# A change to a kernel

A Trainium2 kernel in raw Bass. Each change is traced through the code before it is run; then its result is given, and at the end why.

## The inputs

From the reference program:

~~~python
kernel_name = 'mk_prb_d1_jaxref_r4_87b623'
~~~

The reference program's inputs, by name, type and shape:

~~~text
L0_attn_x: float32 [16, 512, 256]
L0_attn_Wq: float32 [256, 256]
L0_attn_bq: float32 [256]
L0_attn_Wk: float32 [256, 256]
L0_attn_bk: float32 [256]
L0_attn_Wv: float32 [256, 256]
L0_attn_bv: float32 [256]
L0_attn_Wo: float32 [256, 256]
L0_attn_bo: float32 [256]
L0_ffn_gate_w: float32 [8, 256]
L0_ffn_beta: float32 [8]
L0_ffn_gate_proj_w: float32 [8, 256, 512]
L0_ffn_up_proj_w: float32 [8, 256, 512]
L0_ffn_down_proj_w: float32 [8, 512, 256]
L0_ffn_shared_gate_w: float32 [1, 256, 512]
L0_ffn_shared_up_w: float32 [1, 256, 512]
L0_ffn_shared_down_w: float32 [1, 512, 256]
~~~

## The kernel

This version passes the check below. Parts that the changes do not touch are left out, as marked.

~~~python
from contextlib import ExitStack
import concourse.bass as bass
from concourse import mybir
F32 = mybir.dt.float32
F32R = mybir.dt.float32r
BF16 = mybir.dt.bfloat16
F16 = mybir.dt.float16
U32 = mybir.dt.uint32
I32 = mybir.dt.int32
ALU = mybir.AluOpType
ACT = mybir.ActivationFunctionType
AX = mybir.AxisListType
ds = bass.ds
P = 128
# ... lines 15 to 19 left out
def moe_attention_layer(nc, x, wq_t, wk_t, wv_t, wo_t, bq, bk, bv, bo, gate_t, beta,
                        gate_w, up_w, down_w, sh_gate, sh_up, sh_down, out):
    B, S, D = x.shape
    E = gate_w.shape[0]
# ... lines 24 to 26 left out
    T = S // P
# ... lines 28 to 33 left out
    BLK = S
    NBLK = (2 * B * S + E * (BLK - 1)) // BLK
    ROWS = NBLK * BLK
    HALF = BLK // 2
    NPAIR = (2 * B * S // HALF - E) // 2
    NSOLO = (2 * B * S + E * (HALF - 1)) // HALF - 2 * NPAIR
    NRUN = NPAIR + NSOLO
    NBARE = 2 * NBLK - 2 * NPAIR - NSOLO
    NLIST = NRUN + NBARE
# ... lines 43 to 49 stand in the diff
    ctx = ExitStack()
    with ctx:
        def sb(name, shape, dt):
            return ctx.enter_context(nc.sbuf_tensor(name, shape, dt))
        def sem(name):
            return ctx.enter_context(nc.semaphore(name))
# ... lines 56 to 73 left out
        before = sb("before", [P, P], BF16)
        ones = sb("ones", [P, P], BF16)
        mask = sb("mask", [P, 2 * P], F32)
        wo = split_take(2, KD, D)
        beta_sb = sb("beta_sb", [P, E], F32)
        bqk = sb("bqk", [P, 2, KD], F32)
        bo_sb = sb("bo_sb", [P, D], F32)
# ... lines 81 to 89 stand in the diff
        s_const = sem("constants_ready")
# ... lines 91 to 94 left out
        def hold(eng, semaphore, value):
            eng.wait_ge(semaphore, value)
            eng.sem_inc(s_passed, 1)
        def after(eng, semaphore, value):
            if not (isinstance(value, int) and value <= 0):
                eng.wait_ge(semaphore, value)
        def hold_after(eng, semaphore, value):
            if not (isinstance(value, int) and value <= 0):
                hold(eng, semaphore, value)
        def is_first(b):
            return isinstance(b, int) and b == 0
        def projected(eng):
            eng.drain().then_inc(s_proj, 1)
            eng.wait_ge(s_proj, 4)
# ... lines 109 to 117 left out
        FOUR = 4
        L = D + E
        plain_take = layout(plain_arena, PLAIN_WORDS)
# ... lines 121 to 124 left out
        in_col = plain_take(2, T * NC).bitcast(F16).rearrange("p v (n w) -> p v n w", n=2 * T)
        apart = plain_take(2, NC)
        order_t = plain_take(NC)
# ... lines 128 to 132 left out
        steps_f = plain_take(NC)
        order_f = plain_take(NC)
        slot_at = plain_take(T * 2)
        slot_pc = plain_take(2, T * 2)
        col_at = plain_take(2, T * 2)
        within = plain_take(FOUR * T)
        within_neg = plain_take(FOUR * T)
# ... lines 140 to 145 left out
        place = plain_take(T, E)
# ... lines 147 to 159 left out
        column = plain_take(1)
# ... lines 161 to 172 left out
        listed_at = plain_take(2)
# ... lines 174 to 179 stand in the diff
        wvg = split_take(2, KD, L)
        p_xt = split_take(ROW_SLOTS, 2, KD, S)
        p_qk = split_take(2, 2, 2, KD, S)
        member = sb("member", [P, T, E], BF16)
# ... lines 184 to 192 left out
        halves_used = sb("halves_used", [P, 2], BF16)
        s_x = [sem(f"p_x_loaded{u}") for u in range(ROW_SLOTS)]
        s_wqk = sem("p_wqk_loaded")
        s_wvg = sem("p_wv_gate_loaded")
# ... lines 197 to 202 stand in the diff
        s_whi = sem("p_weights_hi")
# ... lines 204 to 224 left out
        p_ps = sem("p_place_steps")
# ... lines 226 to 236 stand in the diff
        p_hu = sem("p_halves_used_known")
# ... lines 238 to 243 left out
        LN, RT, RUN_STEPS = 9, 24, 8
# ... lines 245 to 259 left out
        def store_qk(sp, b, v, which=(0, 1)):
# ... lines 261 to 267 left out
        def p_sync(sp):
# ... lines 269 to 276 left out
            sp.dma_start(wvg_raw[:, :, 0:D], wv_t.rearrange("(k p) n -> p k n", p=P)).then_inc(s_wvg, 16)
            sp.dma_start(wvg_raw[:, :, D:L], gate_t.rearrange("(k p) e -> p k e", p=P)).then_inc(s_wvg, 16)
# ... lines 279 to 286 left out
            def turn(t, r, q):
# ... lines 288 to 295 left out
                if b is not None:
                    v = u % 2
                    sp.wait_ge(p_vb, T * b + T)
# ... lines 299 to 304 stand in the diff
            pool.wait_ge(s_pz, 1)
            pool.affine_select(out=ident[:, :], in_=ident[:, :], compare_op=ALU.not_equal, fill=1.0,
                               base=0, pattern=[[-1, P]], channel_multiplier=1).then_inc(s_const, 1)
            pool.memset(order_f[:, :], 0.0).then_inc(s_oz, 1)
            pool.iota(steps_i[:, 0:E], [[1, E]], base=0, channel_multiplier=0).then_inc(s_iota, 1)
            pool.iota(steps_i[:, E:2 * E], [[0, E]], base=0, channel_multiplier=1).then_inc(s_iota, 1)
            pool.iota(steps_i[:, 2 * E:2 * E + NC], [[1, NC]], base=0, channel_multiplier=0).then_inc(s_iota, 1)
            pool.memset(before[:, :], 1.0).then_inc(s_pz, 1)
# ... lines 313 to 332 left out
            for b in range(B):
                v = b % 2
                flat = slot[:, b * T:(b + 1) * T, :].rearrange("p t k -> p (t k)")
# ... lines 336 to 342 stand in the diff
                then(pool.tensor_scalar(slot_pc[:, 1, :], slot_pc[:, 1, :], ROUND, None, ALU.add))
                then(pool.tensor_scalar(col_at[:, v, :], slot_pc[:, 1, :], -ROUND, None, ALU.add))
# ... lines 345 to 355 stand in the diff
                pe.wait_ge(p_xnr, b + 1)
                after(pe, p_xlo, b)
                after(pe, p_rd, b - 2)
                after(pe, p_or, b - 2)
# ... lines 360 to 378 left out
            def prefix(b):
                pe.wait_ge(p_mb, b + 1)
                pe.wait_ge(p_xlo, min(b + 3, B) if isinstance(b, int) else b + 3)
                pe.matmul(psum[:, 0, 0:T * E], before[:, :], member[:, :, :].rearrange("p a e -> p (a e)"),
                          start=True, stop=False, skip_group_check=True)
                for a in range(T):
                    last = pe.matmul(
                        psum[:, 0, (a + 1) * E:(T + 1) * E].rearrange("p (n e) -> p n e", e=E), ones[:, :],
                        member[:, a:a + 1, :].to_broadcast([P, T - a, E]), start=False, stop=(a == T - 1),
                        skip_group_check=True)
# ... lines 389 to 395 stand in the diff
                for n in range(2 * T):
                    last = pe.matmul(psum[:, 1, 0:NC], in_row[:, v, n, :], in_col[:, v, n, :],
# ... lines 398 to 412 left out
            def turn(t, r, q):
                old_b, old_u, _ = at(t, r, q, -2)
                done_b, _, _ = at(t, r, q, -1)
                b, u, _ = at(t, r, q, 0)
                next_b, next_u, _ = at(t, r, q, 1)
# ... lines 418 to 441 left out
            pe.sem_inc(p_om, 2)
# ... lines 443 to 450 left out
        def p_scalar(act):
            def root(g):
                w = len(GROUPS[g]) * T
                act.wait_ge(p_ln, LN * g + 3)
                act.activation(part[:, 9, 0:w], part[:, 4, 0:w], ACT.Sqrt, bias=eps[:, 0:1]).then_inc(p_root, 1)
            def normalise(b, u, n):
# ... lines 457 to 461 left out
                for a in range(T):
                    last = act.activation(p_xn[:, v, a, :], p_x[:, u, a, :], ACT.Identity,
                                          bias=shifted[:, g % 2, k * T + a:k * T + a + 1],
                                          scale=rstd[:, g % 2, k * T + a:k * T + a + 1])
# ... lines 466 to 469 left out
            def rows_hi(b, u):
                act.wait_ge(p_tr, b + 1)
                for c in range(KD):
                    act.activation(p_xt[:, u, 0, c, :], psum[:, c, :], ACT.Identity,
                                   accum_out=xsum[:, c, ds(b, 1)]).then_inc(p_xhi, 1)
            def proj_hi(b, u, n, k):
                v = u % 2
                if k == 0:
                    after(act, p_qst[v], 64 * pairs(u, n))
                for m in range(KD):
# ... lines 480 to 494 stand in the diff
                if tiles[0] == 0:
                    after(act, p_vst[v], 16 * pairs(u, n))
                    after(act, p_at, b - 1)
                for a in tiles:
                    act.wait_ge(p_vm, T * b + a + 1)
                    act.copy(p_v[:, v, a, :], psum[:, 6 + a % 2, 0:L]).then_inc(p_vb, 1)
# ... lines 501 to 508 stand in the diff
                    proj_hi(*old, 0)
# ... lines 510 to 513 left out
                if old[0] is not None:
                    proj_hi(*old, 1)
# ... lines 516 to 523 stand in the diff
                    act.wait_ge(s_wqk, 32)
                    for n in range(2):
                        act.copy(wqk[:, 0, n, :, :].rearrange("p k n -> p (k n)"), wqk_raw[:, n, :]).then_inc(s_whi, 1)
                    act.wait_ge(s_wvg, 32)
                    act.copy(wvg[:, 0, :, :], wvg_raw[:, :, :]).then_inc(s_whi, 1)
            act.wait_ge(s_const, 1)
            over_turns(turn)
        def p_vector(dve):
# ... lines 532 to 545 left out
            def variance(g):
                w = len(GROUPS[g]) * T
                then, _ = chain(p_ln, LN, g)
# ... lines 549 to 599 left out
            def allot(b):
                then, k = chain(p_rt, RT, b)
                k[0] = 14
                wide = lambda row: row[:, :].unsqueeze(1).to_broadcast([P, T, E])
# ... lines 604 to 607 left out
                dve.tensor_tensor(place[:, :, :], sums[:, 0:T, :], wide(fill), ALU.add).then_inc(p_rd, 1)
# ... lines 609 to 627 left out
                dve.tensor_copy(slot[:, ds(b * T, T), :], slot_f[:, :, :]).then_inc(p_at, 1)
# ... lines 629 to 641 left out
            def token_places(b):
                g = b // FOUR
                here = order_f[:, :] if g == 0 else order_g[:, g - 1, :]
                dve.wait_ge(p_om, b + 3)
                dve.wait_ge(p_or, b + 1)
                if g > 0 and b % FOUR == 0:
                    dve.tensor_copy(here, psum[:, 1, 0:NC]).then_inc(p_or, 1)
                else:
# ... lines 650 to 659 stand in the diff
                    dve.tensor_tensor(wqk[:, 1, n, :, :].rearrange("p k n -> p (k n)"), wqk_raw[:, n, :],
# ... lines 661 to 665 left out
            def first_state():
                then, _ = chain(p_first, 10, 0)
# ... lines 668 to 679 left out
                then(dve.tensor_scalar(within[:, :], steps_f[:, 0:FOUR * T], float(P), 1.0, ALU.mult, ALU.add))
                then(dve.tensor_scalar(within[:, :], within[:, :], column[:, 0:1], None, ALU.add))
# ... lines 682 to 687 stand in the diff
            def block_use():
# ... lines 689 to 703 left out
            def run_places():
# ... lines 705 to 735 left out
                for h in range(2):
                    at = NPAIR + h * (NSOLO + NBARE)
                    last = dve.tensor_scalar(in_list[:, at:at + NSOLO + NBARE], steps_one[:, 0:NSOLO + NBARE],
                                             listed_at[:, h:h + 1], None, ALU.is_equal)
                then(last)
                assert k[0] == RUN_STEPS
# ... lines 742 to 755 stand in the diff
                                ).then_inc(p_own, 1)
            def turn(t, r, q):
                ahead, later, next_, done, old = (at(t, r, q, k) for k in (3, 2, 1, -1, -2))
# ... lines 759 to 775 left out
                if t == B + 1:
                    run_places()
                    last_columns()
                    run_list()
# ... lines 780 to 785 stand in the diff
                    proj_lo(old[0], old[1], 0)
                    proj_lo(old[0], old[1], 1)
                if done[0] is not None and not (isinstance(t, int) and t == B):
# ... lines 789 to 793 left out
            dve.sem_inc(p_lo, 2 * KD)
            dve.sem_inc(p_or, 1)
# ... lines 796 to 801 left out
        b_k = split_take(G, 2, S)
        plain_take = layout(plain_arena, PLAIN_WORDS)
        c_x = plain_take(T, D)
# ... lines 805 to 812 stand in the diff
        assert NPAIR % 4 == 0 and NSOLO == 2 * ROUNDS + 1
# ... lines 814 to 826 left out
        c_whi = sem("c_w_hi")
# ... lines 828 to 835 stand in the diff
        c_hhi = sem("c_hidden_hi")
        c_hlo = sem("c_hidden_lo")
        c_dn = sem("c_down")
        c_yc = sem("c_y_copied")
        c_st = [sem(f"c_y_stored{u}") for u in range(2)]
# ... lines 841 to 860 left out
        def run(i, k):
            if k == len(RUNS):
                i, k = i + 1, 0
            if is_last(i):
                return len(RUNS) * ROUNDS, False, NPAIR, TILES[-1] * ROUNDS
            wide, at = RUNS[k]
            place = 4 * i + at if wide else NPAIR + 1 + 2 * i + at
            return len(RUNS) * i + k, wide, place, TILES[-1] * i + TILES[k]
# ... lines 869 to 876 stand in the diff
                body(ROUNDS - 1, k)
            body(ROUNDS, 0)
# ... lines 879 to 885 left out
        plain_take = layout(plain_arena, PLAIN_WORDS)
        b_x = plain_take(T, D)
        b_o = plain_take(T, D)
        b_y = plain_take(2, T, D)
# ... lines 890 to 900 left out
        b_zc = plain_take(2, 64)
# ... lines 902 to 908 stand in the diff
            hold_after(sp, b_t, 32 * b + 8 * g + 8 - 32)
# ... lines 910 to 917 left out
        def c_sync(sp):
            def weights(e, n):
                for k, w in enumerate((gate_w, up_w, down_w)):
# ... lines 921 to 926 left out
                    sp.dma_start(c_raw[:, k, :].rearrange("p (k n) -> p k n", n=rowsz),
                                 w[ds(e, 1), :, :].rearrange("o (k p) n -> p (o k) n", p=P)).then_inc(c_ldw[k], 16)
# ... lines 929 to 934 left out
            def load_shared():
# ... lines 936 to 949 stand in the diff
                        sp.wait_ge(p_qst[v], 64 * (B // 2))
                        sp.wait_ge(p_vst[v], 16 * (B // 2))
                    sp.wait_ge(b_kz, 1)
                    sp.wait_ge(c_dn, NRUN)
                    load_qk(sp, 0, 0)
                    load_qk(sp, 0, 1)
                    return
# ... lines 957 to 978 stand in the diff
                pool.wait_ge(c_whi, 3 * n + 3)
                pool.tensor_tensor(c_w[:, v, 1, 2, :], c_raw[:, 2, :], c_w[:, v, 0, 2, :].bitcast(F32),
                                   ALU.subtract).then_inc(c_dlo, 1)
# ... lines 982 to 1003 stand in the diff
                    pool.wait_ge(c_tr, n + 2)
                    gather(i + (k + 2) // len(RUNS), (k + 2) % len(RUNS))
# ... lines 1006 to 1011 stand in the diff
                tiles = T if wide else T // 2
                for c in range(KD):
                    for a in range(tiles):
# ... lines 1015 to 1019 left out
            def body(i, k):
                n, wide, _, _ = run(i, k)
                u, tiles = k % 2, (T if wide else T // 2)
                cols = tiles * P
                w = lambda part, n, at, cols: c_w[:, u, part, n, at:at + cols]
                pe.wait_ge(c_xlo, n + 1)
                pe.wait_ge(c_wlo, 2 * n + 2)
                for m in range(MC):
                    if wide:
                        pe.wait_ge(c_mul, 4 * n + m + 1)
                    elif m % 2 == 0:
                        pe.wait_ge(c_mul, 4 * n + m // 2 + 1)
                    gate_up(pe, m, lambda m, n: product(m, n, wide), w,
                            lambda part, c: c_xt[:, u, part, c, 0:cols]).then_inc(c_gu, 1)
                if not is_last(i):
                    _, wide_next, _, gathered = run(i, k + 1)
                    pe.wait_ge(c_ldx, 16 * gathered + 16 * (T if wide_next else T // 2))
                    turn(wide_next)
                pe.wait_ge(c_yc, 2 * n + 2)
                pe.wait_ge(c_dlo, n + 1)
                for m in range(MC):
                    pe.wait_ge(c_hlo, 4 * n + m + 3)
                    last = down(pe, m, tiles, lambda part, m, a: c_h[:, u, part, m, a * P:(a + 1) * P], w)
                last.then_inc(c_dn, 1)
            over_runs(pe, body)
        def c_scalar(act):
            def w_hi(v, piece, n):
                act.wait_ge(c_ldw[piece], 16 * n + 16)
                act.copy(c_w[:, v, 0, piece, :], c_raw[:, piece, :]).then_inc(c_whi, 1)
            def x_hi(v, n, wide):
                cols = S if wide else S // 2
                act.wait_ge(c_tr, n + 1)
                for c in range(KD):
                    act.copy(c_xt[:, v, 0, c, 0:cols], psum[:, 4 + c, 0:cols]).then_inc(c_xhi, 1)
            def shared_hi(j):
                if j == 0:
                    act.wait_ge(b_ldw, 48)
# ... lines 1057 to 1064 stand in the diff
            x_hi(0, 0, True)
            act.wait_ge(p_qst[1], 64 * (B // 2))
# ... lines 1067 to 1073 stand in the diff
                def hid_hi(m):
                    act.wait_ge(c_mul, 4 * n + m + 3)
                    act.copy(c_h[:, u, 0, m, 0:cols], c_hf[:, m % 2, 0:cols]).then_inc(c_hhi, 1)
                for m in range(MC):
                    act.wait_ge(c_gu, 4 * n + m + 1)
                    act.activation(c_sg[:, m % 2, 0:cols], product(m, 0, wide), ACT.Silu).then_inc(c_silu, 1)
                    if m == 0:
                        act.wait_ge(c_dn, n + 1)
                    if m >= 1:
                        hid_hi(m - 1)
                    if more and m < (3 if wide else 2):
                        w_hi(1 - u, m, n + 1)
                    if not more and m < 3:
                        shared_hi(m)
                hid_hi(MC - 1)
                if more:
# ... lines 1090 to 1101 stand in the diff
        def c_vector(dve):
# ... lines 1103 to 1118 left out
            dve.sem_inc(c_mul, 2)
            dve.sem_inc(c_hlo, 2)
# ... lines 1121 to 1125 left out
            dve.tensor_scalar(bv_col[:, :], bv_col[:, :], 1.0 + S * ATTN_EPS, None, ALU.mult).then_inc(p_bvs, 1)
            dve.wait_ge(p_bvs, 1)
            dve.wait_ge(p_vs, 1)
            for m in range(2):
                dve.tensor_scalar(vtot[:, :, m], psum[:, 6, m * B:(m + 1) * B], ATTN_EPS, bv_col[:, m:m + 1],
                                  ALU.mult, ALU.add).then_inc(c_yc, 1)
            def body(i, k):
                n, wide, _, _ = run(i, k)
                u, tiles = k % 2, (T if wide else T // 2)
                cols = tiles * P
                more = not is_last(i)
                def hid_lo(m):
                    dve.wait_ge(c_hhi, 4 * n + m + 1)
                    dve.tensor_tensor(c_h[:, u, 1, m, 0:cols], c_hf[:, m % 2, 0:cols],
                                      c_h[:, u, 0, m, 0:cols].bitcast(F32), ALU.subtract).then_inc(c_hlo, 1)
                for m in range(MC):
                    dve.wait_ge(c_silu, 4 * n + m + 1)
                    dve.wait_ge(c_hlo, 4 * n + m + 1)
                    dve.tensor_tensor(c_hf[:, m % 2, 0:cols], product(m, 1, wide),
                                      c_sg[:, m % 2, 0:cols], ALU.mult).then_inc(c_mul, 1)
                    if m >= 1:
                        hid_lo(m - 1)
                    if more and m < 2:
                        w_lo(1 - u, m, n + 1)
                    if not more and m < 3:
                        shared_lo(m)
                hid_lo(MC - 1)
# ... lines 1153 to 1159 stand in the diff
            over_runs(dve, body)
# ... lines 1161 to 1194 left out
        b_clo = sem("b_context_lo")
# ... lines 1196 to 1202 stand in the diff
        b_st = sem("b_result_stored")
# ... lines 1204 to 1212 left out
        def valid(b):
            return not isinstance(b, int) or 0 <= b < B
# ... lines 1215 to 1232 left out
        def b_sync(sp):
            def load_v(b, g):
                s = g % 2
                hold_after(sp, b_vc, 4 * b + g - 1)
                sp.dma_start(b_vd[:, s, :, :], v_d[ds(b, 1), :, :, g * 64:(g + 1) * 64].rearrange(
                    "o p a c -> p (o a) c")).then_inc(b_ldv[s], 16)
# ... lines 1239 to 1244 stand in the diff
                             ).then_inc(b_zbl[c], 16)
            def turn(t):
                for h in range(H):
# ... lines 1248 to 1260 left out
                    if h == 8 and valid(t):
# ... lines 1262 to 1267 stand in the diff
                                     ).then_inc(b_ldo, 16)
            turns(sp, turn)
        def b_gpsimd(pool):
# ... lines 1271 to 1287 left out
            def hidden_lo(b, m):
# ... lines 1289 to 1302 stand in the diff
                pool.tensor_tensor(v, v, bo_sb[:, :].unsqueeze(1).to_broadcast([P, 2, D]), ALU.add).then_inc(b_f, 1)
            def add_routed(b, half, n):
                v = b_o[:, 2 * half:2 * half + 2, :]
                pool.wait_ge(b_sc, 8 * b + 4 * half + 4)
                pool.wait_ge(b_f, 6 * b + (half + 1 if n == 0 else 2 * half + 3))
                pool.tensor_tensor(v, v, b_y[:, n, 2 * half:2 * half + 2, :], ALU.add).then_inc(b_f, 1)
            def turn(t):
                for h in range(H):
# ... lines 1311 to 1320 left out
                    if b is not None:
# ... lines 1322 to 1329 stand in the diff
            pool.wait_ge(b_wlo, 3)
# ... lines 1331 to 1334 left out
        def b_tensor(pe):
            def scores(b, r):
                g, p, half = r // 4, r % 4 // 2, r % 2
# ... lines 1338 to 1355 left out
            def scores_t(b, r):
                g, p, half = r // 4, r % 4 // 2, r % 2
# ... lines 1358 to 1462 left out
        def b_scalar(act):
            def maxima_hi(b, g):
                act.wait_ge(b_nt, 4 * b + g + 1)
                after(act, b_ldm[g % 2], 16 * (2 * b + g // 2))
                act.copy(b_m[0:16, g % 2, 0, :], psum[0:16, 5, 0:P]).then_inc(b_nhi, 1)
# ... lines 1468 to 1475 left out
            def exponentials(b, r):
                g, p, half = r // 4, r % 4 // 2, r % 2
# ... lines 1478 to 1482 left out
                for par in range(2):
                    act.wait_ge(b_t, 32 * b + 2 * r + par + 1)
                    act.activation(b_pt[:, g % 2, 2 * p + par, 4 * half:4 * half + n, :].rearrange("p k s -> p (k s)"),
                                   psum[:, 2 + par, 0:n * P], ACT.Exp, scale=SCALE).then_inc(b_ex, 1)
# ... lines 1487 to 1492 left out
            def copy_sums(b, g):
# ... lines 1494 to 1496 left out
                act.copy(b_u[:, g % 2, :], psum[:, 4, :]).then_inc(b_ue, 1)
# ... lines 1498 to 1503 left out
            def context_hi(b, c):
                act.wait_ge(b_uz, 2 * b + c + 1)
                act.wait_ge(b_vts, b + 1)
                act.activation(b_uc[:, c, :], b_uc[:, c, :], ACT.Identity, bias=b_vt[:, c:c + 1]).then_inc(b_cs, 1)
                act.wait_ge(b_cs, 2 * b + c + 1)
                act.copy(b_cx[:, 0, c, :], b_uc[:, c, :]).then_inc(b_chi, 1)
            def silu(b, m):
                act.wait_ge(b_gu, 4 * b + m + 1)
                after(act, b_gt, 4 * b + m)
                act.activation(b_sg[:, :], psum[:, 7, :], ACT.Tanh, scale=0.5).then_inc(b_silu, 1)
            def hidden_hi(b, m):
                act.wait_ge(b_mul, 4 * b + m + 1)
                act.copy(b_h[:, 0, m, :], b_hf[:, m % 2, :]).then_inc(b_hhi, 1)
            def rows_hi(b, c):
                act.wait_ge(b_tr, 2 * b + c + 1)
# ... lines 1519 to 1539 stand in the diff
                    b, g = due_group(t, h, LAG_M)
# ... lines 1541 to 1581 left out
        def b_vector(dve):
            def masked_max(b, r):
                g, p, half = r // 4, r % 4 // 2, r % 2
# ... lines 1585 to 1618 left out
            def finish(b, half):
                dve.wait_ge(b_yy, 4 * b + 2 * half + 2)
                dve.wait_ge(b_f, 6 * b + 2 * half + 4)
                v = b_o[:, 2 * half:2 * half + 2, :].rearrange("p a d -> p (a d)")
                dve.tensor_tensor(v, psum[:, 7 - half, :], v, ALU.add).then_inc(b_fin, 1)
# ... lines 1624 to 1647 left out
        def _(sp):
# ... lines 1649 to 1652 left out
        def _(pool):
# ... lines 1654 to 1657 left out
        def _(act):
# ... lines 1659 to 1663 left out
        def _(dve):
# ... lines 1665 to 1669 left out
        def _(pe):
# ... lines 1671 to 1700 left out
~~~

## The check

Each version is built for the chip and then run in the instruction-level simulator with its race detector on. The run must end, and the outputs must be finite and agree with the reference within bounds. A version can fail by a data race, a semaphore race, a deadlock, NaN or inf, wrong values, a read of memory that it has not written, or a refusal by the build. The simulator fills memory that was never written with NaN and refuses most reads of bytes that still belong to an earlier tile.

## Change 1, to the kernel above

~~~diff
--- before.py
+++ after.py
@@ -43,7 +43,7 @@
     xf = x.rearrange("b s d -> (b s) d")
     of = out.rearrange("b s d -> (b s) d")
     xn_d = nc.dram_tensor("xn_d", (B * S, D), F32).ap()
-    y_d = nc.dram_tensor("y_d", (ROWS, D), F32).ap()
+    y_d = nc.dram_tensor("y_d", (2 * B * S + ROWS, D), F32).ap()
     q_d = nc.dram_tensor("q_d", (B, D, 2, S), F32).ap()
     k_d = nc.dram_tensor("k_d", (B, D, 2, S), F32).ap()
     v_d = nc.dram_tensor("v_d", (B, P, T, D + E), F32).ap()
@@ -81,9 +81,9 @@
         slot = sb("slot", [P, NT, 2], U32)
         coef = sb("coef", [P, NT, 2], F32)
         sched = sb("sched", [P, 2, NLIST], I32)
-        run_ix = sb("run_ix", [P, 2, T], U32)
+        run_ix = sb("run_ix", [P, 3, 2, T], U32)
         NC = NBLK * BLK // P
-        order = sb("order", [P, NC], U32)
+        order = sb("order", [P, 2, NC], U32)
         vtot = sb("vtot", [P, B, KD], F32)
         rz_d = nc.dram_tensor("rz_d", (2, 2 * HG, S), F32).ap()
         s_w = sem("weights_loaded")
@@ -174,6 +174,10 @@
         steps_one = plain_take(NPAIR)
         in_list = plain_take(NPAIR + 2 * (NSOLO + NBARE))
         unit_id = plain_take(2)
+        own_row = plain_take(NC)
+        token = plain_take(NC)
+        second = plain_take(NC)
+        unheld = plain_take(NC)
         split_take = layout(split_arena, SPLIT_WORDS)
         split_take(2, KD, D)
         wqk = split_take(2, 2, KD, D)
@@ -197,6 +201,7 @@
         s_small = sem("p_vectors_loaded")
         s_wo = sem("p_wo_loaded")
         s_steps = sem("p_steps_ready")
+        s_own = sem("p_own_rows_begun")
         s_oz = sem("p_order_zeroed")
         s_pz = sem("p_zeroed")
         s_iota = sem("p_iota")
@@ -226,11 +231,13 @@
         p_oh = sem("p_rows_marked")
         p_ch = sem("p_columns_marked")
         p_ca = sem("p_columns_apart")
-        MARKED = 5
+        POOL_MARKS, ACT_MARKS = (0, 1, 3, 5, 7), (2, 4, 6)
+        assert 2 * T == len(POOL_MARKS) + len(ACT_MARKS)
         p_om = sem("p_order_summed")
         p_or = sem("p_order_read")
         p_os = sem("p_order_steps")
         p_ord = sem("p_order_known")
+        p_tok = sem("p_token_steps")
         p_first = sem("p_first_state_steps")
         p_bvs = sem("p_v_bias_scaled")
         p_oc = sem("p_owner_steps")
@@ -299,6 +306,9 @@
                     sp.dma_start(v_d[ds(b, 1), :, :, :].rearrange("o p a c -> p (o a c)"),
                                  p_v[:, v, :, :].rearrange("p a c -> p (a c)")).then_inc(p_vst[v], 16)
             over_turns(turn)
+        def signed_token(b, n):
+            a = b % FOUR * T + n // 2
+            return (within, within_neg)[n % 2][:, a:a + 1]
         def p_gpsimd(pool):
             pool.memset(eps[:, :], EPS).then_inc(s_const, 1)
             pool.memset(ident[:, :], 0.0).then_inc(s_pz, 1)
@@ -336,7 +346,7 @@
                 pool.wait_ge(p_at, b + 1)
                 if b >= 2:
                     pool.wait_ge(p_om, b + 1)
-                    pool.wait_ge(p_ch, (2 * T - MARKED) * (b - 1))
+                    pool.wait_ge(p_ch, len(ACT_MARKS) * (b - 1))
                 then = chain(b)
                 then(pool.tensor_copy(slot_at[:, :], flat))
                 then(pool.tensor_scalar(slot_pc[:, 1, :], slot_at[:, :], 1.0 / P, 0.5 * (1 - P) / P, ALU.mult, ALU.add))
@@ -345,11 +355,10 @@
                 then(pool.tensor_scalar(slot_pc[:, 0, :], col_at[:, v, :], -float(P), None, ALU.mult))
                 then(pool.tensor_tensor(slot_pc[:, 0, :], slot_pc[:, 0, :], slot_at[:, :], ALU.add))
                 for n in range(2 * T):
+                    if n in POOL_MARKS and b < B - 1:
+                        pool.tensor_scalar(in_col[:, v, n, :], steps_f[:, :], col_at[:, v, n:n + 1],
+                                           signed_token(b, n), ALU.is_equal, ALU.mult)
                     last = pool.tensor_scalar(in_row[:, v, n, :], steps_f[:, 0:P], slot_pc[:, 0, n:n + 1], None, ALU.is_equal)
-                    if n < MARKED and b < B - 1:
-                        a = b % FOUR * T + n // 2
-                        pool.tensor_scalar(in_col[:, v, n, :], steps_f[:, :], col_at[:, v, n:n + 1],
-                                           within[:, a:a + 1], ALU.is_equal, ALU.mult)
                 last.then_inc(p_oh, 1)
         def p_tensor(pe):
             def turn_rows(b, v):
@@ -389,7 +398,7 @@
                 last.then_inc(p_pre, 1)
             def tokens_to_slots(b, v):
                 pe.wait_ge(p_oh, b + 1)
-                pe.wait_ge(p_ch, (2 * T - MARKED) * (b + 1))
+                pe.wait_ge(p_ch, len(ACT_MARKS) * (b + 1))
                 if b == B - 1:
                     pe.wait_ge(p_lastc, 1)
                 pe.wait_ge(p_or, b + 1)
@@ -480,15 +489,15 @@
                     act.wait_ge(p_mm, 4 * b + 2 * k + m + 1)
                     act.activation(p_qk[:, v, k, 0, m, :], psum[:, 2 + 2 * k + m, :], ACT.Identity,
                                    bias=bqk[:, k, m:m + 1]).then_inc(p_hi, 1)
-            def mark_column(b, u, n):
-                done, a = (2 * T - MARKED) * b + n - MARKED, b % FOUR * T + n // 2
+            def mark_column(b, u, k):
+                n, done, a = ACT_MARKS[k], len(ACT_MARKS) * b + k, b % FOUR * T + ACT_MARKS[k] // 2
                 act.wait_ge(p_ps, 6 * b + 4)
-                after(act, p_ch, done if b == B - 1 and n == MARKED else done - 1)
-                act.activation(apart[:, n % 2, :], steps_f[:, :], ACT.Abs, bias=col_at[:, u % 2, n:n + 1], scale=-1.0
+                after(act, p_ch, done if b == B - 1 and k == 0 else done - 1)
+                act.activation(apart[:, k % 2, :], steps_f[:, :], ACT.Abs, bias=col_at[:, u % 2, n:n + 1], scale=-1.0
                                ).then_inc(p_ca, 1)
                 act.wait_ge(p_ca, done + 1)
                 after(act, p_om, b + 1)
-                act.activation(in_col[:, u % 2, n, :], apart[:, n % 2, :], ACT.Relu, bias=within[:, a:a + 1],
+                act.activation(in_col[:, u % 2, n, :], apart[:, k % 2, :], ACT.Relu, bias=within[:, a:a + 1],
                                scale=within_neg[:, a:a + 1]).then_inc(p_ch, 1)
             def values_out(b, u, n, tiles):
                 v = u % 2
@@ -501,8 +510,8 @@
             def turn(t, r, q):
                 now, later, next_, old = (at(t, r, q, k) for k in (0, 2, 1, -2))
                 if t == B + 1:
-                    for n in range(MARKED, 2 * T):
-                        mark_column(old[0], old[1], n)
+                    for k in range(len(ACT_MARKS)):
+                        mark_column(old[0], old[1], k)
                 if old[0] is not None:
                     if isinstance(t, int) and t == 2:
                         act.wait_ge(s_small, 64)
@@ -516,8 +525,8 @@
                 for a in range(T):
                     if now[0] is not None:
                         values_out(*now, (a,))
-                    if old[0] is not None and t < B + 1 and a > 0 and MARKED + a - 1 < 2 * T:
-                        mark_column(old[0], old[1], MARKED + a - 1)
+                    if old[0] is not None and t < B + 1 and 0 < a <= len(ACT_MARKS):
+                        mark_column(old[0], old[1], a - 1)
                 if later[0] is not None:
                     normalise(*later)
                 if isinstance(t, int) and t == -2:
@@ -650,10 +659,11 @@
                     dve.tensor_tensor(here, psum[:, 1, 0:NC], here, ALU.add).then_inc(p_or, 1)
                 if g > 0 and b % FOUR == FOUR - 1:
                     dve.wait_ge(p_or, b + 2)
-                    dve.tensor_scalar(order_t[:, :], here, 1.0, float(FOUR * S * g), ALU.min, ALU.mult)
+                    dve.tensor_scalar(order_t[:, :], here, 1.0, -1.0, ALU.min, ALU.max)
                     dve.tensor_tensor(order_f[:, :], order_f[:, :], here, ALU.add).then_inc(p_os, 1)
                     dve.wait_ge(p_os, 2 * g - 1)
-                    dve.tensor_tensor(order_f[:, :], order_f[:, :], order_t[:, :], ALU.add).then_inc(p_os, 1)
+                    dve.scalar_tensor_tensor(out=order_f[:, :], in0=order_t[:, :], scalar=float(FOUR * S * g),
+                                             in1=order_f[:, :], op0=ALU.mult, op1=ALU.add).then_inc(p_os, 1)
             def split_weights():
                 for n in range(2):
                     dve.wait_ge(s_whi, n + 1)
@@ -682,6 +692,10 @@
                 dve.tensor_scalar(within_neg[:, :], within[:, :], -1.0, None, ALU.mult)
                 dve.tensor_scalar(block_end[:, :], column[:, :], 1.0, float(BLK), ALU.add, ALU.mult)
                 dve.tensor_scalar(steps_one[:, :], steps_f[:, 0:NPAIR], 1.0, None, ALU.add)
+                dve.tensor_scalar(own_row[:, :], steps_f[:, :], float(P), column[:, 0:1], ALU.mult, ALU.add
+                                  ).then_inc(s_own, 1)
+                dve.wait_ge(s_own, 1)
+                dve.tensor_scalar(own_row[:, :], own_row[:, :], float(2 * B * S + 1), None, ALU.add)
                 for h in range(2):
                     last = dve.tensor_scalar(unit_id[:, h:h + 1], column[:, :], 2.0, float(h), ALU.mult, ALU.add)
                 last.then_inc(s_steps, 1)
@@ -742,14 +756,25 @@
             def last_columns():
                 v = (B - 1) % 2
                 dve.wait_ge(p_ps, 6 * (B - 1) + 4)
-                for n in range(MARKED):
-                    a = (B - 1) % FOUR * T + n // 2
+                for n in POOL_MARKS:
                     last = dve.tensor_scalar(in_col[:, v, n, :], steps_f[:, :], col_at[:, v, n:n + 1],
-                                             within[:, a:a + 1], ALU.is_equal, ALU.mult)
+                                             signed_token(B - 1, n), ALU.is_equal, ALU.mult)
                 last.then_inc(p_lastc, 1)
             def order_known():
                 dve.wait_ge(p_os, 2 * (B // FOUR - 1))
-                dve.tensor_scalar(order[:, :], order_f[:, :], -1.0, 0.0, ALU.add, ALU.max).then_inc(p_ord, 1)
+                dve.scalar_tensor_tensor(out=token[:, :], in0=order_f[:, :], scalar=-1.0, in1=order_f[:, :],
+                                         op0=ALU.mult, op1=ALU.max).then_inc(p_tok, 1)
+                dve.wait_ge(p_tok, 1)
+                dve.tensor_scalar(order[:, 0, :], token[:, :], -1.0, 0.0, ALU.add, ALU.max).then_inc(p_ord, 1)
+            def rows_known():
+                dve.tensor_scalar(second[:, :], order_f[:, :], 0.0, float(B * S), ALU.is_lt, ALU.mult)
+                dve.scalar_tensor_tensor(out=unheld[:, :], in0=order_f[:, :], scalar=0.0, in1=own_row[:, :],
+                                         op0=ALU.is_equal, op1=ALU.mult).then_inc(p_tok, 1)
+                dve.wait_ge(p_tok, 2)
+                dve.tensor_tensor(second[:, :], second[:, :], unheld[:, :], ALU.add).then_inc(p_tok, 1)
+                dve.wait_ge(p_tok, 3)
+                dve.scalar_tensor_tensor(out=order[:, 1, :], in0=token[:, :], scalar=-1.0, in1=second[:, :],
+                                         op0=ALU.add, op1=ALU.add).then_inc(p_ord, 1)
             def run_list():
                 dve.wait_ge(p_rl, 1)
                 dve.tensor_copy(sched[0:1, :, :], psum[0:1, 0, 128:256].rearrange("p (n w) -> p n w", n=2)[:, :, 0:NLIST]
@@ -780,6 +805,7 @@
                     proj_lo(old[0], old[1], 0)
                     token_places(old[0])
                     order_known()
+                    rows_known()
                     proj_lo(old[0], old[1], 1)
                     return
                 if old[0] is not None:
@@ -805,8 +831,7 @@
         c_sg = plain_take(2, S)
         c_y = plain_take(2, T, D)
         c_hf = plain_take(2, S)
-        c_zeros = plain_take(D)
-        plain_take(3840 - D)
+        plain_take(3840)
         c_raw = plain_take(3, 1024)
         RUNS = ((True, 0), (False, 0), (True, 1), (True, 2), (False, 1), (True, 3))
         ROUNDS = NPAIR // 4
@@ -828,8 +853,6 @@
         c_wlo = sem("c_gate_up_w_lo")
         c_dlo = sem("c_down_w_lo")
         c_ix = sem("c_run_rows_staged")
-        c_zero = sem("c_zero_rows_ready")
-        c_bare = sem("c_unused_rows_zeroed")
         c_gu = sem("c_gate_up")
         c_silu = sem("c_silu")
         c_mul = sem("c_hidden")
@@ -869,8 +892,14 @@
         TILES = [0]
         for wide, _ in RUNS:
             TILES.append(TILES[-1] + (T if wide else T // 2))
+        def scattered(i, k):
+            earlier_tiles = sum(T if RUNS[j][0] else T // 2 for j in range(k % 2, k, 2))
+            return 16 * (TILES[-1] // 2 * i + earlier_tiles)
+        assert all(sum(T if RUNS[j][0] else T // 2 for j in range(u, len(RUNS), 2)) == TILES[-1] // 2 for u in range(2))
         def over_runs(eng, body):
-            with eng.Fori(0, ROUNDS - 1) as i:
+            for k in range(len(RUNS)):
+                body(0, k)
+            with eng.Fori(1, ROUNDS - 1) as i:
                 for k in range(len(RUNS)):
                     body(i, k)
             for k in range(len(RUNS)):
@@ -902,7 +931,6 @@
         b_rz = plain_take(2, 64)
         b_vt = sb("b_vt", [P, KD], F32)
         b_cf = sb("b_cf", [P, T, 2], F32)
-        b_ix = sb("b_ix", [P, T, 2], U32)
         b_ldqk = [sem(f"b_qk_loaded{g}") for g in range(G)]
         b_t = sem("b_scores_transposed")
         def load_qk(sp, b, g):
@@ -936,14 +964,6 @@
                 for n, w in enumerate((sh_gate, sh_up, sh_down)):
                     sp.dma_start(b_raw[:, n, :].rearrange("p (k n) -> p k n", n=w.shape[2]),
                                  w.rearrange("o (k p) n -> p (o k) n", p=P)).then_inc(b_ldw, 16)
-            def zero_bare():
-                sp.wait_ge(c_zero, 1)
-                for u in range(2):
-                    sp.wait_ge(c_st[u], 16 * (len(RUNS) // 2 * (ROUNDS - 1) + 1) + 16)
-                for n in range(NBARE):
-                    unit = sp.value_load(sched[0:1, 1, NRUN + n:NRUN + n + 1], min_val=0, max_val=2 * NBLK - 1)
-                    sp.dma_start(y_d[ds(HALF * unit, HALF), :].rearrange("(a p) d -> p a d", p=P),
-                                 c_zeros[:, :].unsqueeze(1).to_broadcast([P, T // 2, D])).then_inc(c_bare, 16)
             def body(i, k):
                 if is_last(i):
                     for v in range(2):
@@ -957,22 +977,26 @@
                 n, _, _, _ = run(i, k)
                 _, _, place, _ = run(i, k + 1)
                 weights(sp.value_load(sched[0:1, 0, ds(place, 1)], min_val=0, max_val=E - 1), n)
-                if isinstance(i, int) and k == 2:
-                    zero_bare()
                 if isinstance(i, int) and k == 3:
                     load_shared()
             over_runs(sp, body)
         def c_gpsimd(pool):
             def gather(i, k):
                 n, wide, place, _ = run(i, k)
-                v, tiles = k % 2, (T if wide else T // 2)
+                v, tiles = k % 3, (T if wide else T // 2)
                 unit = pool.value_load(sched[0:1, 1, ds(place, 1)], min_val=0, max_val=2 * NBLK - (2 if wide else 1))
-                pool.tensor_copy(run_ix[:, v, 0:tiles], order[:, ds(2 * unit, tiles)]).then_inc(c_ix, 1)
+                pool.tensor_copy(run_ix[:, v, :, 0:tiles], order[:, :, ds(2 * unit, tiles)]).then_inc(c_ix, 1)
                 hold(pool, c_ix, n + 1)
                 for a in range(tiles):
                     pool.indirect_dma_start(c_x[:, a, :], None, xn_d,
-                                            bass.IndirectOffsetOnAxis(run_ix[:, v, a:a + 1], 0)
+                                            bass.IndirectOffsetOnAxis(run_ix[:, v, 0, a:a + 1], 0)
                                             ).then_inc(c_ldx, 16)
+            def scatter(i, k):
+                n, wide, _, _ = run(i, k)
+                hold(pool, c_yc, 2 * n + 4)
+                for a in range(T if wide else T // 2):
+                    pool.indirect_dma_start(y_d, bass.IndirectOffsetOnAxis(run_ix[:, k % 3, 1, a:a + 1], 0),
+                                            c_y[:, k % 2, a, :], None).then_inc(c_st[k % 2], 16)
             def down_lo(i, k):
                 n, _, _, _ = run(i, k)
                 v = k % 2
@@ -982,22 +1006,22 @@
             pool.wait_ge(p_xnr, B)
             for v in range(2):
                 pool.wait_ge(p_xst[v], 16 * (B // 2))
-            pool.wait_ge(p_ord, 1)
+            pool.wait_ge(p_ord, 2)
             pool.wait_ge(p_own, 1)
             gather(0, 0)
             pool.wait_ge(s_proj, 4)
             down_lo(0, 0)
             pool.wait_ge(c_tr, 1)
             gather(0, 1)
-            pool.memset(c_zeros[:, :], 0.0).then_inc(c_zero, 1)
             for v in range(2):
                 pool.wait_ge(p_qst[v], 64 * (B // 2))
             pool.memset(b_k.bitcast(F32), 1.0).then_inc(b_kz, 1)
             pool.memset(b_nm[:, :, :], 0.0).then_inc(b_nz, 1)
             def body(i, k):
+                n, wide, _, _ = run(i, k)
                 if is_last(i):
+                    scatter(i, k)
                     return
-                n, wide, _, _ = run(i, k)
                 if wide:
                     down_lo(i, k + 1)
                 if not (isinstance(n, int) and n == NRUN - 2):
@@ -1006,6 +1030,7 @@
                 if not wide:
                     pool.wait_ge(c_dn, n + 2)
                     down_lo(i, k + 1)
+                scatter(i, k)
             over_runs(pool, body)
         def c_tensor(pe):
             def turn(wide):
@@ -1057,8 +1082,6 @@
                 act.activation(b_w[:, 0, j, :], b_raw[:, j, :], ACT.Copy,
                                scale=(0.5 if j == 2 else 1.0)).then_inc(b_whi, 1)
             act.sem_inc(c_dn, 1)
-            act.sem_inc(c_st[0], 16)
-            act.sem_inc(c_st[1], 16)
             for piece in range(3):
                 w_hi(0, piece, 0)
             act.wait_ge(p_qst[0], 64 * (B // 2))
@@ -1067,7 +1090,7 @@
             act.wait_ge(s_wo, 32)
             act.copy(wo[:, 0, :, :], wo_raw[:, :, :]).then_inc(s_whi, 1)
             def body(i, k):
-                n, wide, place, _ = run(i, k)
+                n, wide, _, _ = run(i, k)
                 u, tiles = k % 2, (T if wide else T // 2)
                 cols = tiles * P
                 more = not is_last(i)
@@ -1090,12 +1113,6 @@
                     x_hi(1 - u, n + 1, run(i, k + 1)[1])
                     if not wide:
                         w_hi(1 - u, 2, n + 1)
-                if isinstance(i, int) and i == ROUNDS - 1 and k == 2:
-                    act.wait_ge(c_bare, 16 * NBARE)
-                unit = act.value_load(sched[0:1, 1, ds(place, 1)], min_val=0, max_val=2 * NBLK - (2 if wide else 1))
-                act.wait_ge(c_yc, 2 * n + 4)
-                act.dma_start(y_d[ds(HALF * unit, tiles * P), :].rearrange("(a p) d -> p a d", p=P),
-                              c_y[:, u, 0:tiles, :]).then_inc(c_st[u], 16)
             over_runs(act, body)
             act.activation(coef[:, :, :].rearrange("p t k -> p (t k)"),
                            coef[:, :, :].rearrange("p t k -> p (t k)"), ACT.Sigmoid).then_inc(s_coef, 1)
@@ -1153,7 +1170,7 @@
                 if more:
                     x_lo(1 - u, n + 1, run(i, k + 1)[1])
                 dve.wait_ge(c_dn, n + 2)
-                dve.wait_ge(c_st[u], 16 * (len(RUNS) // 2 * i + k // 2) + 16)
+                after(dve, c_st[u], scattered(i, k))
                 for h in range(tiles // 2):
                     dve.tensor_copy(c_y[:, u, 2 * h:2 * h + 2, :].rearrange("p a d -> p (a d)"),
                                     psum[:, 6 + h, :]).then_inc(c_yc, 1 if wide else 2)
@@ -1196,7 +1213,7 @@
         b_yy = sem("b_rows_projected")
         b_stg = sem("b_staged")
         b_vts = sem("b_value_total_staged")
-        b_ga = [sem(f"b_gathered{half}") for half in range(2)]
+        b_ga = sem("b_routed_loaded")
         b_sc = sem("b_routed_scaled")
         b_f = sem("b_routed_added")
         b_fin = sem("b_result_half_ready")
@@ -1239,6 +1256,14 @@
             def store_reciprocal(b, c):
                 hold(sp, b_rc, 2 * b + c + 1)
                 sp.dma_start(rz_d[c, :, :].rearrange("h (k s) -> (h k) s", s=64), b_rz[0:64, c, :]).then_inc(b_rs, 16)
+            def load_routed(b):
+                if is_first(b):
+                    for u in range(2):
+                        sp.wait_ge(c_st[u], scattered(ROUNDS, 0) + (32 if u == 0 else 0))
+                hold_after(sp, b_f, 6 * b)
+                for n in range(2):
+                    sp.dma_start(b_y[:, n, :, :], y_d[ds(n * B * S + b * S, S), :].rearrange("(a p) d -> p a d", p=P)
+                                 ).then_inc(b_ga, 16)
             def spread_reciprocal(b, c):
                 hold(sp, b_rs, 16 * (2 * b + c) + 16)
                 sp.dma_start(b_zb[:, c, :], rz_d[c, :, :].unsqueeze(1).to_broadcast([2 * HG, DH, S])
@@ -1262,6 +1287,8 @@
                         hold_after(sp, b_tr, 2 * t)
                         sp.dma_start(b_x[:, :, :], xn_d[ds(t * S, S), :].rearrange("(a p) d -> p a d", p=P)
                                      ).then_inc(b_ldx, 16)
+                    if h == 6 and valid(t - 1):
+                        load_routed(t - 1)
                     if h == 10 and valid(t - 1):
                         hold_after(sp, b_st, 16 * (t - 1))
                         sp.dma_start(b_o[:, :, :], xf[ds((t - 1) * S, S), :].rearrange("(a p) d -> p a d", p=P)
@@ -1289,14 +1316,6 @@
                 pool.wait_ge(b_hhi, 4 * b + m + 1)
                 pool.tensor_tensor(b_h[:, 1, m, :], b_hf[:, m % 2, :], b_h[:, 0, m, :].bitcast(F32),
                                    ALU.subtract).then_inc(b_hlo, 1)
-            def gather(b, k):
-                half, a, n = k // 4, k // 2, k % 2
-                if k == 0:
-                    pool.wait_ge(b_f, 6 * b) if not is_first(b) else None
-                    hold(pool, b_stg, b + 1)
-                pool.indirect_dma_start(b_y[:, n, a, :], None, y_d,
-                                        bass.IndirectOffsetOnAxis(b_ix[:, a, n:n + 1], 0)
-                                        ).then_inc(b_ga[half], 16)
             def add_bias(b, half):
                 v = b_o[:, 2 * half:2 * half + 2, :]
                 pool.wait_ge(b_ldo, 16 * b + 16)
@@ -1322,8 +1341,6 @@
                         hidden_lo(b, m)
                     if h < 4 and valid(t - 2):
                         add_routed(t - 2, h // 2, h % 2)
-                    if 4 <= h < 12 and valid(t - 1):
-                        gather(t - 1, h - 4)
                     if h in (12, 14) and valid(t - 1):
                         add_bias(t - 1, (h - 12) // 2)
             pool.wait_ge(c_dlo, NRUN)
@@ -1519,21 +1536,18 @@
                 act.copy(b_xt[:, 0, c, :], psum[:, 5 - c, :]).then_inc(b_xhi, 1)
             def stage(b):
                 if is_first(b):
-                    for u in range(2):
-                        act.wait_ge(c_st[u], 16 * ((NRUN + 1 - u) // 2) + 16)
-                after(act, b_ga[1], 64 * b)
-                if is_first(b):
                     act.wait_ge(s_coef, 1)
-                act.copy(b_ix[:, :, :], slot[:, ds(b * T, T), :])
+                after(act, b_sc, 8 * b)
                 act.copy(b_cf[:, :, :], coef[:, ds(b * T, T), :]).then_inc(b_stg, 1)
             def stage_total(b):
                 after(act, b_clo, 2 * b)
                 act.copy(b_vt[:, :], vtot[:, ds(b, 1), :].rearrange("p o g -> p (o g)")).then_inc(b_vts, 1)
             def scale_routed(b, k):
-                half, a, n = k // 4, k // 2, k % 2
+                a, n = k // 2, k % 2
                 if k == 0:
                     act.wait_ge(b_stg, b + 1)
-                act.wait_ge(b_ga[half], 64 * b + 64)
+                if k == 0:
+                    act.wait_ge(b_ga, 32 * b + 32)
                 act.activation(b_y[:, n, a, :], b_y[:, n, a, :], ACT.Copy, scale=b_cf[:, a, n:n + 1]).then_inc(b_sc, 1)
             def turn(t):
                 for h in range(H):
~~~

### Trace

1. Hunks in order.
- y_d grows to 2*B*S + ROWS rows. run_ix becomes [P,3,2,T] and order [P,2,NC].
- Four NC-word takes are added at the end of the first phase's plain arena. Semaphores s_own and p_tok are new. MARKED becomes POOL_MARKS/ACT_MARKS.
- `signed_token` picks within or within_neg. The Pool marking loop, `mark_column`, `last_columns` and the group merge follow it.
- first_state writes own_row; `order_known` and `rows_known` fill order[:,0] and order[:,1].
- c_zeros, c_zero, c_bare and zero_bare go. `scattered` is new. `over_runs` peels round 0.
- The Pool engine gains `scatter` (indirect DMA, c_y to y_d), replacing the ACT store. DVE waits on c_st by tiles.
- The last phase drops b_ix and `gather`. `load_routed` on SP fills b_y, with b_ga as one semaphore.

2. Sizes. `NPAIR % 4 == 0 and NSOLO == 2 * ROUNDS + 1` holds for B=16, E=8, S=512, used here as sample numbers: NPAIR=28, ROUNDS=7, NSOLO=15, NBLK=39, NC=156. The plain arena's total cannot be formed from the printed lines, so neither the fit of 624 more words nor their overlap with c_raw can be decided.

3. Do signed tokens survive? n%2 is the choice, and n//2 the tile. Even n uses within, odd n within_neg. ACT marks 2, 4, 6 are all even, and Relu of within − within·|d| stays positive for them. The largest magnitude is 15*128+1+127 = 2048, exact in F16. The merge uses sign = max(min(here,1),−1), then sign*2048*g + order_f, so −5 at g=1 becomes −2053. That is right.

4. Rows. For an empty slot, order_f=0: token=0, second=own_row, row = −1 + 2BS+1+128c+p = 2BS+128c+p, whose maximum is 2BS+ROWS−1, inside y_d. For a negative slot: |t|−1+BS. Rows are distinct. `rows_known` waits on p_tok 2 and 3 between its dependent steps, and the Pool engine waits `p_ord, 2`. Closed.

5. Is apart's alternation broken by k%2? Slots run 0,1,0 per block, so the next block's k=0 reuses the slot just read, with a wait of done−1. Both accesses are on ScalarE, the order is read, then overwrite, and between them ACT waits on `p_mm` counts that PE raises after its `p_ch` wait. The last block waits the full `done`. In the Pool loop the in_row of n=7 still carries p_oh, and in_col of n=7 now stands before it, so the increment follows all marks.

6. Counts of c_st. Each tile adds 16. Parity 0 has runs of 4, 4, 2 tiles and parity 1 of 2, 4, 4: 10 each, equal to TILES[-1]//2. DVE at (0,0) and (0,1) gets 0 and skips; at (0,2) it waits 64; at (1,0), 160; at (6,2), 960+64. Only earlier scatters of that parity are issued by then, since scatter n waits `2 * n + 4` on c_yc. `load_routed` waits scattered(7,0)=1120, plus 32 for the final solo. The total agrees.

7. run_ix with three slots. Pool body n does gather(n+2), then scatter(n); body n+1 does gather(n+3), whose tensor_copy writes slot n%3, the slot that scatter(n) uses as offsets. The Pool wait between them is `c_tr, n + 3`, the transposes of run n+2, which PE makes in its body n+1 before its c_yc wait. DVE's c_st wait reached so far covers scatter n−2 only. Nothing waits for scatter n to complete. Whether the offsets count as read at descriptor generation or until completion is not stated by the Trainium skill, so this is a possible race, not a certain one.

8. The peel. `over_runs` now runs `body(0, k)` for k=0..5 with the Python integer 0, then Fori from 1, then body(ROUNDS−1,k), then body(ROUNDS,0). Which bodies test for an integer? Before, an integer i meant only the tail rounds. The ACT test on `i == ROUNDS - 1` is deleted, and Pool's test names n == NRUN−2. SP retains:
`if isinstance(i, int) and k == 3: load_shared()`.
At (0,3) this is true. At (6,3) it is true again. So load_shared runs twice.

9. What does load_shared do? Its def stands directly before line 936, so its whole body is the loop of three DMAs, each writing b_raw[:, n, :] with `.then_inc(b_ldw, 16)`. It contains no wait. The first call raises b_ldw to 48 early in round 0. The second, in round 6, writes the same three pieces and takes it to 96.

10. Is the second write ordered with its reader? ACT in the final run (n = NRUN−1) does `if j == 0: act.wait_ge(b_ldw, 48)`, then reads b_raw[:, j, :]. The 48 was already met by round 0's load, so the wait says nothing of the second load. Could a later weight load cover it? SP issues weights at (6,4) and (6,5) afterwards and ACT waits on their c_ldw, which may cover it. But no wait on b_ldw orders the second DMA write of b_raw before the ACT read of b_raw.

11. The two loads against each other: SP shows no wait on b_ldw between them. ACT waits on b_ldw only in the final run, and the second writes the same bytes. This is write against write, met in round 6, before the read in step 10. The values are identical, so wrong numbers do not follow from the reload itself. Where b_raw lies is left out; if it shares bytes with a buffer of the run loop, loading it at round 0 also lands on live data.

12. Could this count as a semaphore race? With two loads raising b_ldw and a wait for only 48, that report is conceivable. A deadlock does not follow, since b_ldw only ends higher than awaited.

13. Remaining places. b_ga: 32 per block, and load_routed holds for b_f 6*b before overwriting b_y, with add_routed reading after b_sc. `stage` now waits b_sc 8*b before rewriting b_cf, which scale_routed reads. SP's b_y load precedes ACT's `b_ga, 32 * b + 32`. These close.

14. Weighing. The certain fault on every schedule seems to be the double load_shared caused by the peeled integer round, if the waits on c_ldw do not cover it: two writes of b_raw and a wait of 48 that says nothing of the second. The run_ix reuse is a second, possible one of the same kind, and would be met sooner. The forecast is a data race, with a semaphore race as the less likely report.

Verdict before the run: it fails with a data race (chance of passing: 5 in 100).

### Result

The version failed with a data race.

~~~text
RaceCondition: Single-core race (core 0)
WRITE(run_ix) without proper synchronization with prior op READ(run_ix) that updates c_y_stored0 to 16, but this WRITE only waited on c_y_stored0 >= 0.
Prior Instruction I-1691 :  PL DMACopy out=[dt.float32@y_d_set:[[256, 36352], [1, 256]]] in=[dt.float32@plain_arena_set+2048:[[20480, 128], [1, 256]], dt.uint32@run_ix_set+4:[[24, 128], [1, 1]], R[Pool_last_index_1689]] queue=qPoolDynamic mode=Copy oob_is_err=True cce_op=AluOpType.bypass single_packet=False ant_dge_precooked=False  update:S[c_y_stored0]+=16
Current Instruction I-1711 :  PL TensorCopy out=[dt.uint32@run_ix_set:[[24, 128], [1, 8]]] in=[dt.uint32@order_set:R[Pool_tmp_1716][[312, 128], [156, 2], [1, 4]]]  update:S[c_run_rows_staged]++1
~~~

## Trying a fix

Step 7 found it: run_ix has three slots, so I-1711, the copy of gather(0, 3), overwrites the offsets that run 0's scatter I-1691 still reads. Pool must first await run n-3's c_st total. Step 8's repeated load_shared, round 0 and last, is also mended.

~~~diff
--- before.py
+++ after.py
@@ -978,5 +978,5 @@
                 _, _, place, _ = run(i, k + 1)
                 weights(sp.value_load(sched[0:1, 0, ds(place, 1)], min_val=0, max_val=E - 1), n)
-                if isinstance(i, int) and k == 3:
+                if isinstance(i, int) and i == ROUNDS - 1 and k == 3:
                     load_shared()
             over_runs(sp, body)
@@ -985,4 +985,6 @@
                 n, wide, place, _ = run(i, k)
                 v, tiles = k % 3, (T if wide else T // 2)
+                before_i, before_k = (i - 1, len(RUNS) - 1) if k == 0 else (i, k - 1)
+                after(pool, c_st[before_k % 2], scattered(before_i, before_k))
                 unit = pool.value_load(sched[0:1, 1, ds(place, 1)], min_val=0, max_val=2 * NBLK - (2 if wide else 1))
                 pool.tensor_copy(run_ix[:, v, :, 0:tiles], order[:, :, ds(2 * unit, tiles)]).then_inc(c_ix, 1)
~~~

Run n-1 shares parity with run n-3, so `scattered` of run n-1 counts exactly the scatters through n-3: 64 for gather(0, 3). All are already issued by Pool, so the wait cannot deadlock, and later increments of that semaphore follow it. The first three gathers skip it. No space is added. load_shared again runs once, in the last round. The remaining risk is a later fault in unprinted arena layouts or the last phase. Chance of passing: 77 in 100.

The patched version passed the check.

The run confirms the `run_ix` wait; the patched version was not run on a chip. The patch cures the fault: each reuse of a slot now waits for exactly the scatters through run n-3 of that parity. It gives up the overlap of a gather with run n-3's scatter still in flight. The `load_shared` hunk was not tested alone, so step 8's repeated load as a fault is not proven.

## Why change 1 failed

The checker counts a DMA's offset read as lasting until the DMA's completion semaphore arrives. `c_tr` shows that rows were gathered and transposed, which does not show that the last scatter to read the slot has finished. Before the change each slot held gather offsets only, and PE waited on `c_ldx` before transposing, so `c_tr` covered every reader.

Chip harm is unclear. The Trainium skill's GPSIMD page says that consecutive Pool instructions are no barrier between the Q7 cores, but that alone does not settle when the offsets have been read.

The trace in hindsight. The failure was forecast, but chiefly for a cause that the run did not report. Step 7 found the reported pair with the right slot and waits. Step 14 demoted it to "a second, possible one" under `load_shared`, calling that "The certain fault on every schedule".

Step 7's "The Pool wait between them is `c_tr, n + 3`" holds for the reported pair; when run n+1 is wide, `down_lo` adds a `c_whi` wait there too.

The result settles step 7's doubt for the checker. Steps 8 and 9 describe code really there: `load_shared` is called at (0, 3) and (6, 3). The failing run stopped before the second call, and the patched version removes the repeat through `i == ROUNDS - 1`. Step 2 left the arena fit open on unseen lines; the patched version passed with those takes in place. The sums in steps 3, 4 and 6 recount correctly.

To carry over. When a buffer gains a further DMA reader, check that the write reusing its slot is ordered after that DMA's completion, for instance by a wait on its semaphore or by a wait on something that itself follows such a wait. The wait that covered the first reader need not cover the new one.
